# A change to a kernel

A Trainium2 kernel in raw Bass. Each change is traced through the code before it is run; then its result is given, and at the end why.

## The reference

~~~python
import numpy as np
import jax
import jax.numpy as jnp
def _softmax(x, axis=-1):
    return jax.nn.softmax(x, axis=axis)
def _gelu(x):
    return jax.nn.gelu(x, approximate=True)
def _silu(x):
    return jax.nn.silu(x)
def _sigmoid(x):
    return jax.nn.sigmoid(x)
def _layernorm(x, axis=-1, eps=1e-05):
    m = jnp.mean(x, axis=axis, keepdims=True)
    v = jnp.var(x, axis=axis, keepdims=True)
    return (x - m) / jnp.sqrt(v + eps)
def _scatter_add(tgt, idx, src, axis=0):
    return tgt.at[idx].add(src)
def _segment_sum(src, seg, n):
    return jax.ops.segment_sum(src, seg, n)
kernel_name = 'mk_gnn_resnorm_d2_gnn_r8_ef6e15'
def setup_inputs(seed: int=0):
    np.random.seed(seed)
    _w = jnp.asarray
    def _rec_inputs():
        import jax
        import jax.numpy as jnp
        _gk = jax.random.key(seed)
        x = -0.000202 + 1 * jax.random.normal(jax.random.fold_in(_gk, 1), (6250, 128), jnp.float32)
        _s = jax.random.randint(jax.random.fold_in(_gk, 2), (100000,), 0, 6250, jnp.int32)
        _d = jax.random.randint(jax.random.fold_in(_gk, 3), (100000,), 0, 6250, jnp.int32)
        _loop = jnp.arange(6250, dtype=jnp.int32)
        src = jnp.concatenate([_s, _d, _loop])
        dst = jnp.concatenate([_d, _s, _loop])
        _o = jnp.argsort(dst, stable=True)
        src = src[_o]
        dst = dst[_o]
        edge_type_8 = jax.random.randint(jax.random.fold_in(_gk, 13), (206250,), 0, 8, jnp.int32)
        edge_weight = jax.random.uniform(jax.random.fold_in(_gk, 14), (206250,), jnp.float32, 0.0, 0.999998)
        return (x, src, dst, edge_type_8, edge_weight)
    x, src, dst, edge_type_8, edge_weight = _rec_inputs()
    def _L0_gnn_setup():
        import jax, jax.numpy as jnp
        import numpy as np
        N_NODES = 6250
        N_EDGES = 100000
        IN_DIM = 128
        OUT_DIM = 128
        NUM_RELS = 8
        key = jax.random.key(seed)
        k_feat, k_rel, k_w, k_src, k_dst, k_rt = jax.random.split(key, 6)
        feat = jax.random.normal(k_feat, (N_NODES, IN_DIM), dtype=jnp.float32)
        limit = float(np.sqrt(6.0 / (IN_DIM + OUT_DIM)))
        rel_emb = jax.random.uniform(k_rel, (NUM_RELS, IN_DIM, OUT_DIM), dtype=jnp.float32, minval=-limit, maxval=limit)
        edge_weight = jax.random.uniform(k_w, (N_EDGES,), dtype=jnp.float32)
        src = jax.random.randint(k_src, (N_EDGES,), 0, N_NODES, dtype=jnp.int32)
        dst = jax.random.randint(k_dst, (N_EDGES,), 0, N_NODES, dtype=jnp.int32)
        rel_type = jax.random.randint(k_rt, (N_EDGES,), 0, NUM_RELS, dtype=jnp.int32)
        return {'feat': feat, 'rel_emb': rel_emb, 'edge_weight': edge_weight, 'src': src, 'dst': dst, 'rel_type': rel_type}
    _L0_gnn_all = _L0_gnn_setup()
    _L0_gnn_in = {k: v for k, v in _L0_gnn_all.items() if k in ('rel_emb',)}
    del _L0_gnn_all
    def _L1_gnn_setup():
        import jax, jax.numpy as jnp
        import numpy as np
        N_NODES = 6250
        N_EDGES = 100000
        DIM = 128
        BN_EPS = 1e-05
        key = jax.random.key(seed)
        ks = jax.random.split(key, 12)
        d = DIM
        s = 1.0 / np.sqrt(d)
        x = jax.random.normal(ks[0], (N_NODES, d), dtype=jnp.float32)
        edge_index = jax.random.randint(ks[1], (2, N_EDGES), 0, N_NODES, dtype=jnp.int64)
        W_msg = jax.random.uniform(ks[2], (d, d), jnp.float32, -s, s)
        b_msg = jax.random.uniform(ks[3], (d,), jnp.float32, -s, s)
        sa = 1.0 / np.sqrt(2 * d)
        W_att = jax.random.uniform(ks[4], (2 * d, 1), jnp.float32, -sa, sa)
        b_att = jax.random.uniform(ks[5], (1,), jnp.float32, -sa, sa)
        W_ih = jax.random.uniform(ks[6], (3 * d, d), jnp.float32, -s, s)
        b_ih = jax.random.uniform(ks[7], (3 * d,), jnp.float32, -s, s)
        W_hh = jax.random.uniform(ks[8], (3 * d, d), jnp.float32, -s, s)
        b_hh = jax.random.uniform(ks[9], (3 * d,), jnp.float32, -s, s)
        gamma = jnp.ones((d,), jnp.float32)
        beta = jnp.zeros((d,), jnp.float32)
        return {'x': x, 'edge_index': edge_index, 'W_msg': W_msg, 'b_msg': b_msg, 'W_att': W_att, 'b_att': b_att, 'W_ih': W_ih, 'b_ih': b_ih, 'W_hh': W_hh, 'b_hh': b_hh, 'gamma': gamma, 'beta': beta}
    _L1_gnn_all = _L1_gnn_setup()
    _L1_gnn_in = {k: v for k, v in _L1_gnn_all.items() if k in ('W_msg', 'b_msg', 'W_att', 'b_att', 'W_ih', 'b_ih', 'W_hh', 'b_hh', 'gamma', 'beta')}
    del _L1_gnn_all
    return {'x': x, 'src': src, 'dst': dst, 'edge_type_8': edge_type_8, 'edge_weight': edge_weight, 'L0_gnn_rel_emb': _L0_gnn_in['rel_emb'], 'L1_gnn_W_msg': _L1_gnn_in['W_msg'], 'L1_gnn_b_msg': _L1_gnn_in['b_msg'], 'L1_gnn_W_att': _L1_gnn_in['W_att'], 'L1_gnn_b_att': _L1_gnn_in['b_att'], 'L1_gnn_W_ih': _L1_gnn_in['W_ih'], 'L1_gnn_b_ih': _L1_gnn_in['b_ih'], 'L1_gnn_W_hh': _L1_gnn_in['W_hh'], 'L1_gnn_b_hh': _L1_gnn_in['b_hh'], 'L1_gnn_gamma': _L1_gnn_in['gamma'], 'L1_gnn_beta': _L1_gnn_in['beta']}
def reference(x, src, dst, edge_type_8, edge_weight, L0_gnn_rel_emb, L1_gnn_W_msg, L1_gnn_b_msg, L1_gnn_W_att, L1_gnn_b_att, L1_gnn_W_ih, L1_gnn_b_ih, L1_gnn_W_hh, L1_gnn_b_hh, L1_gnn_gamma, L1_gnn_beta):
    import jax
    import jax.numpy as jnp
    def _L0_gnn_ref(feat, rel_emb, edge_weight, src, dst, rel_type):
        import jax, jax.numpy as jnp
        import numpy as np
        N_NODES = 6250
        N_EDGES = 100000
        IN_DIM = 128
        OUT_DIM = 128
        NUM_RELS = 8
        src_feat = feat[src]
        num_rels = rel_emb.shape[0]
        msg = jnp.zeros((src_feat.shape[0], rel_emb.shape[2]), dtype=src_feat.dtype)
        for r in range(num_rels):
            mask = (rel_type == r)[:, None]
            msg = msg + jnp.where(mask, src_feat @ rel_emb[r], jnp.zeros((), dtype=src_feat.dtype))
        msg = msg * edge_weight[:, None]
        return jax.ops.segment_sum(msg, dst, num_segments=feat.shape[0])
    def _L1_gnn_ref(x, edge_index, W_msg, b_msg, W_att, b_att, W_ih, b_ih, W_hh, b_hh, gamma, beta):
        import jax, jax.numpy as jnp
        import numpy as np
        N_NODES = 6250
        N_EDGES = 100000
        DIM = 128
        BN_EPS = 1e-05
        num_nodes, d = x.shape
        src = edge_index[0]
        dst = edge_index[1]
        xs = x[src]
        xd = x[dst]
        att = jax.nn.sigmoid(xs @ W_att[:d] + xd @ W_att[d:] + b_att)
        messages = (xs @ W_msg + b_msg) * att
        aggregated = jax.ops.segment_sum(messages, dst, num_segments=num_nodes)
        gi = aggregated @ W_ih.T + b_ih
        gh = x @ W_hh.T + b_hh
        i_r, i_z, i_n = jnp.split(gi, 3, axis=1)
        h_r, h_z, h_n = jnp.split(gh, 3, axis=1)
        r = jax.nn.sigmoid(i_r + h_r)
        z = jax.nn.sigmoid(i_z + h_z)
        n = jnp.tanh(i_n + r * h_n)
        h_new = (1.0 - z) * n + z * x
        mean = jnp.mean(h_new, axis=0)
        var = jnp.var(h_new, axis=0)
        return gamma * (h_new - mean) * jax.lax.rsqrt(var + BN_EPS) + beta
    edge_index = jnp.stack([src, dst])
    x = _layernorm(x + _L0_gnn_ref(x, L0_gnn_rel_emb, edge_weight, src, dst, edge_type_8), axis=-1)
    x = _layernorm(x + _L1_gnn_ref(x, edge_index, L1_gnn_W_msg, L1_gnn_b_msg, L1_gnn_W_att, L1_gnn_b_att, L1_gnn_W_ih, L1_gnn_b_ih, L1_gnn_W_hh, L1_gnn_b_hh, L1_gnn_gamma, L1_gnn_beta), axis=-1)
    return x
_drawn_inputs = setup_inputs
def setup_inputs(seed=0):
    import zlib
    import numpy as np
    out = dict(_drawn_inputs(seed))
    spreads = {'L1_gnn_gamma': (1.0, 0.2), 'L1_gnn_beta': (0.0, 0.1)}
    factors = {'L1_gnn_b_ih': 4.217, 'L1_gnn_b_hh': 5.288}
    for name, (base, spread) in spreads.items():
        noise = np.random.default_rng([zlib.crc32(name.encode()), seed]).standard_normal(out[name].shape)
        drawn = base * np.exp(spread * noise) if base else spread * noise
        out[name] = jnp.asarray(drawn.astype(out[name].dtype))
    for name, factor in factors.items():
        out[name] = (out[name] * factor).astype(out[name].dtype)
    return out
~~~

## The kernel

This version passes the check below. Parts that the changes do not touch are left out, as marked.

~~~python
import concourse.bass as bass
from concourse import mybir
from contextlib import ExitStack
F32 = mybir.dt.float32
I32 = mybir.dt.int32
F16 = mybir.dt.float16
U32 = mybir.dt.uint32
ALU = mybir.AluOpType
ACT = mybir.ActivationFunctionType
AX = mybir.AxisListType
P = 128
NODES = 6250
FEAT = 128
RELS = 8
EDGES = 206250
EPS = 1e-5
TILES = 13
GROUP = TILES * P
GROUPS = -(-EDGES // GROUP)
LAST_EDGES = EDGES - (GROUPS - 1) * GROUP
SLOTS = 4
ROUNDS = GROUPS // SLOTS
WINDOW = 58
WINDOWS = -(-NODES // WINDOW)
BLOCKS = -(-NODES // P)
LAST_ROWS = NODES - (BLOCKS - 1) * P
PADDED = BLOCKS * P
SUM_COLS = PADDED + WINDOW
CHUNK = 448
CHUNKS = PADDED // CHUNK
MSG_ROW = FEAT + 1
MSG_ALL = FEAT + 2
PANEL = 8
PANELS = -(-GROUPS // PANEL)
LAST_PANEL = GROUPS - (PANELS - 1) * PANEL
CHUNK_BLOCKS = 7
COUNT_CHUNKS = BLOCKS // CHUNK_BLOCKS
BANK_BLOCKS = 8
BANKS = -(-BLOCKS // BANK_BLOCKS)
BANK_COLS = BANK_BLOCKS * WINDOW
PANEL_COLS = PANEL * WINDOW
TILE_WINDOW = 16
KEYS = BLOCKS * TILE_WINDOW
TILE_START = [min(max(round(P * NODES / EDGES * t) - 5, 0), WINDOW - TILE_WINDOW) for t in range(TILES)]
HOT_SLOTS = 4
WORDS = 6
ROWS_WORD = 4
COUNT_COLS = BLOCKS * WINDOW
NO_MATCH = -1.0
REL_TURN = 8
REL_TURNS = (BLOCKS - 1) // REL_TURN
BASE_TURN = 1
WORDS_TURN = 2
WORD_STORES = 4
QUAD = 4
QUAD_COLS = QUAD * P
QUADS = -(-BLOCKS // QUAD)
X1_BATCHES = ((0, 5), (5, 9), (9, QUADS))
AHEAD = X1_BATCHES[0][1]
OUT_BATCHES = ((0, 4), (4, 8), (8, 11), (11, QUADS))
assert TILE_START[-1] + TILE_WINDOW == WINDOW and PANELS % 2 == 0 and COUNT_CHUNKS * CHUNK_BLOCKS == BLOCKS
assert GROUPS % WORD_STORES == 0 and REL_TURNS * REL_TURN + 1 == BLOCKS and ROUNDS * SLOTS == GROUPS and (BLOCKS - 1) % 4 == 0 and CHUNKS * CHUNK == PADDED
def build(nc, x, src, dst, edge_type, edge_weight, rel_emb, w_msg, b_msg, w_att, b_att, w_ih, b_ih,
          w_hh, b_hh, gamma, beta, out):
    ctx = ExitStack()
    with ctx:
        def sb(name, shape, dt=F32):
            return ctx.enter_context(nc.sbuf_tensor(name, shape, dt))
        def sem(name):
            return ctx.enter_context(nc.semaphore(name))
        rel_table = nc.dram_tensor("rel_table", (NODES, RELS * FEAT), F32, kind="Internal").ap()
        rel_table_rows = rel_table.rearrange("n (r f) -> (n r) f", r=RELS)
        count_table = nc.dram_tensor("count_table", (GROUPS, P, COUNT_COLS), F16, kind="Internal").ap()
        edge_table = nc.dram_tensor("edge_table", (P, GROUPS * WORDS * TILES), I32, kind="Internal").ap()
        msg_table = nc.dram_tensor("msg_table", (NODES, MSG_ROW), F32, kind="Internal").ap()
        ident = sb("ident", [P, P])
# ... lines 77 to 95 left out
        nodes_t = node_space[:, 0:PADDED]
        sums_t = node_space[:, PADDED:]
        att_rows = sb("att_rows", [P, SUM_COLS])
        row_space = sb("row_space", [P, BLOCKS * MSG_ALL])
        node_rows = row_space[:, 0:PADDED]
# ... lines 101 to 151 left out
        psum = ctx.enter_context(nc.psum_tensor("psum", [P, 8, 512], F32))
# ... lines 153 to 187 left out
            def __init__(self, tag, slots):
                self.words_here = [sem(f"words_here_{tag}{s}") for s in range(slots)]
                self.rows_here = [sem(f"rows_here_{tag}{s}") for s in range(slots)]
                self.sigmoids_ready = sem(f"sigmoids_ready_{tag}")
                self.shifted = sem(f"shifted_{tag}")
                self.select_ready = sem(f"select_ready_{tag}")
                self.summed = sem(f"summed_{tag}")
                self.added = sem(f"added_{tag}")
# ... lines 196 to 227 left out
        n_input = sem("n_input")
# ... lines 229 to 236 left out
        y_scaled = sem("y_scaled")
        y_turned = sem("y_turned")
        y_copied = sem("y_copied")
        y_stats = sem("y_stats")
        out_dve = sem("out_dve")
# ... lines 242 to 244 left out
        def bank_width(c):
            return min(BANK_BLOCKS, BLOCKS - c * BANK_BLOCKS) * WINDOW
        def over_blocks(engine, body):
            with engine.Fori(0, (BLOCKS - 1) // 4) as r:
                for s in range(4):
                    body(r * 4 + s, r, s)
            body(BLOCKS - 1, (BLOCKS - 1) // 4, 0)
        def quad_blocks(q):
            return range(q * QUAD, min((q + 1) * QUAD, BLOCKS))
        def quad_cols(q):
            return slice(q * QUAD_COLS, min((q + 1) * QUAD_COLS, PADDED))
        def quad_width(q):
            return len(quad_blocks(q)) * P
        def quad_rows(array, q):
            rows = array[q * QUAD_COLS:min((q + 1) * QUAD_COLS, NODES), :]
            blocks = len(quad_blocks(q))
            return rows.rearrange("(b p) f -> p b f", b=blocks), P if blocks > 1 else LAST_ROWS
        def rel_turns(engine, body, first, end):
            with engine.Fori(first, end) as turn:
                for s in range(REL_TURN):
                    body(turn * REL_TURN + s, turn, s)
        def load_edges(engine, to, array, here):
            full = (GROUPS - 1) * GROUP
            engine.dma_start(to[0:GROUPS - 1, :],
                             array[0:full].rearrange("(g e) -> g e", e=GROUP)).then_inc(here, 16)
            engine.dma_start(to[GROUPS - 1:GROUPS, 0:LAST_EDGES],
                             array[full:EDGES].rearrange("(g e) -> g e", g=1)).then_inc(here, 16)
        def msg_block(i):
            return row_space[:, columns(i, MSG_ALL)]
        def columns(i, width):
            return slice(i * width, (i + 1) * width) if isinstance(i, int) else bass.ds(i * width, width)
        def by_case(engine, windows_fit, every):
            case_value = engine.value_load(case_i[0:1, 0:1], min_val=0, max_val=1)
            with engine.If(case_value < 1):
                windows_fit()
            with engine.Else():
                every()
        def over_panels(engine, body):
            with engine.Fori(0, PANELS // 2 - 1) as turn:
                for parity in range(2):
                    body(turn * 2 + parity, turn, parity, PANEL)
            body(PANELS - 2, PANELS // 2 - 1, 0, PANEL)
            body(PANELS - 1, PANELS // 2 - 1, 1, LAST_PANEL)
        WORD_COLS = WORDS * TILES
        def load_words(sp, g, s, here):
            sp.dma_start(words[:, s, :, :].rearrange("p w t -> p (w t)"),
                         edge_table[:, columns(g, WORD_COLS)]).then_inc(here, 16)
        @block.sync
        def _(sp):
            def load_x(turn, half):
                first = turn * REL_TURN + half * 4
                sp.wait_ge(x_turned, first + 4)
                sp.dma_start(x_slots[:, half * 4:half * 4 + 4, :],
                             x[bass.ds(first * P, 4 * P), :].rearrange("(b p) f -> p b f", b=4))\
                  .then_inc(x_here[half], 16)
            def store_rows(i, turn, s):
                sp.wait_ge(rel_copied, i + 3)
                rows = LAST_ROWS if isinstance(i, int) and i == BLOCKS - 1 else P
                sp.dma_start(rel_table[bass.ds(i * P, rows), :], table_slots[0:rows, s % 4, :])\
                  .then_inc(rel_stored[s % 4], 16)
# ... lines 305 to 323 left out
            def words_layer0():
                with sp.Fori(0, ROUNDS) as r:
                    for s in range(SLOTS):
                        g = r * SLOTS + s
                        sp.wait_ge(one_window.added, g + 1)
                        load_words(sp, g, s, one_window.words_here[s])
            def words_all(layer):
                sems = all_windows[layer]
                def run():
                    with sp.Fori(0, GROUPS) as g:
                        sp.wait_ge(sems.added, g * WINDOWS + 1)
                        load_words(sp, g, 0, sems.words_here[0])
                return run
            by_case(sp, words_layer0, words_all(0))
            def counts_layer1():
                for s in range(2):
                    sp.wait_ge(counts_stored[s], 16 * (2 * ROUNDS + 1))
                def load_counts(k, turn, parity, groups):
                    for c in range(COUNT_CHUNKS):
                        sp.wait_ge(factors_ready, k * BLOCKS + (c + 1) * CHUNK_BLOCKS)
                        cols = slice(c * CHUNK_BLOCKS * WINDOW, (c + 1) * CHUNK_BLOCKS * WINDOW)
                        counts_from = count_table[bass.ds(k * PANEL, groups), :, cols]
                        sp.dma_start(counts[:, c, 0:groups, :], counts_from.rearrange("g p n -> p g n"))\
                          .then_inc(counts_here[c], 16)
                over_panels(sp, load_counts)
            def tables_layer1():
                sp.wait_ge(msg_biased, QUADS)
                def store_messages(i, r, s):
                    rows = LAST_ROWS if isinstance(i, int) and i == BLOCKS - 1 else P
                    sp.dma_start(msg_table[bass.ds(i * P, rows), :], msg_block(i)[0:rows, 0:MSG_ROW])\
                      .then_inc(msg_stored[s], 16)
                over_blocks(sp, store_messages)
                words_all(1)()
            by_case(sp, counts_layer1, tables_layer1)
            for q in range(QUADS):
                sp.wait_ge(out_dve, q + 1)
                sp.wait_ge(out_act, min(q + 1, QUADS - 1))
                to, partitions = quad_rows(out, q)
                sp.dma_start(to, node_rows[0:partitions, quad_cols(q)].rearrange("p (b f) -> p b f", f=FEAT))\
                  .then_inc(out_stored, 16)
            sp.wait_ge(out_stored, 16 * QUADS)
        @block.gpsimd
        def _(pool):
            pool.memset(ident[:, :], 0.0).then_inc(ident_made, 1)
            pool.memset(ones[:, :], 1.0).then_inc(consts_made, 1)
            pool.memset(eps[:, :], EPS).then_inc(consts_made, 1)
# ... lines 370 to 388 left out
            pool.dma_start(w_hh_rows[:, :, :], w_hh.rearrange("(g p) f -> p g f", p=P)).then_inc(weights_here, 16)
            pool.dma_start(b_ih_c[:, :], b_ih.rearrange("(g p) -> p g", p=P), allow_slow_non_contiguous=True).then_inc(weights_here, 16)
            pool.dma_start(b_hh_c[:, :], b_hh.rearrange("(g p) -> p g", p=P), allow_slow_non_contiguous=True).then_inc(weights_here, 16)
            pool.dma_start(gamma_c[:, :], gamma.rearrange("(p a) -> p a", a=1)).then_inc(weights_here, 16)
            pool.dma_start(beta_c[:, :], beta.rearrange("(p a) -> p a", a=1)).then_inc(weights_here, 16)
# ... lines 394 to 409 left out
            pool.wait_ge(words_stored, 16 * WORD_STORES)
            pool.memset(sums_t[:, :], 0.0).then_inc(sums_clear, 1)
            def gather_group(table, width, plane, s, rows_here):
                pool.sem_inc(gathers_begun, 1)
                for t in range(TILES):
                    pool.indirect_dma_start(
                        out=gathered[:, s, t, 0:width], out_offset=None, in_=table,
                        in_offset=bass.IndirectOffsetOnAxis(ap=words[:, s, plane, t:t + 1].bitcast(U32),
                                                            axis=0)).then_inc(rows_here, 16)
            def gather_layer0():
                sems = one_window
                with pool.Fori(0, ROUNDS) as r:
                    for s in range(SLOTS):
                        pool.wait_ge(sems.words_here[s], (r + 1) * 16)
                        gather_group(rel_table_rows, FEAT, ROWS_WORD, s, sems.rows_here[s])
            def gather_all(layer, table, width):
                sems = all_windows[layer]
                def run():
                    with pool.Fori(0, GROUPS) as g:
                        pool.wait_ge(sems.words_here[0], (g + 1) * 16)
                        gather_group(table, width, ROWS_WORD + layer, 0, sems.rows_here[0])
                return run
# ... lines 432 to 436 left out
            def clear_sums(q):
                pool.wait_ge(rows_added, q + 3)
                last_col = SUM_COLS if q == QUADS - 1 else quad_cols(q).stop
                pool.memset(sums_t[:, q * QUAD_COLS:last_col], 0.0).then_inc(sums_clear, 1)
            def bias_messages(q):
                blocks = quad_blocks(q)
                pool.wait_ge(msg_copied, blocks[-1] // 2 + 3)
                rows = row_space[:, blocks[0] * MSG_ALL:(blocks[-1] + 1) * MSG_ALL]\
                    .rearrange("p (b m) -> p b m", b=len(blocks))
                pool.tensor_add(rows, rows, table_bias[:, :].rearrange("p (b m) -> p b m", b=1)
                                .broadcast_to((P, len(blocks), MSG_ALL))).then_inc(msg_biased, 1)
# ... lines 448 to 453 left out
            def q_windows():
                def fill(k, turn, parity, groups):
                    pool.wait_ge(sigmoids_ready, (k + 1) * BLOCKS)
                    for i in range(groups):
                        base = pool.value_load(base_row[0:1, bass.ds(k * PANEL + PANEL + i, 1)], min_val=0,
                                               max_val=NODES - 1)
                        last = pool.tensor_copy(q_panel[:, parity, i * WINDOW:(i + 1) * WINDOW],
                                                att_rows[:, bass.ds(base, WINDOW)])
                    last.then_inc(q_ready, 1)
                pool.wait_ge(att_copied, QUADS + 2)
                pool.wait_ge(att_end_clear, 1)
                over_panels(pool, fill)
            def gather_messages():
                for s in range(4):
                    pool.wait_ge(msg_stored[s], 16 * ((BLOCKS - 1) // 4 + (2 if s == 0 else 1)))
                gather_all(1, msg_table, MSG_ROW)()
            by_case(pool, q_windows, gather_messages)
        @block.scalar
        def _(act):
# ... lines 473 to 483 left out
            def copy_xt(i, turn, s):
                act.wait_ge(x_turned, i + 9)
                act.wait_ge(rel_mm, i + 1)
                nc.scalar.activation(xt_slots[:, s % 2, :], psum[:, 2 + s % 2, 0:P], ACT.Copy)\
                  .then_inc(xt_copied, 1)
            def evacuate(i, turn, s):
                act.wait_ge(rel_mm, i + 3)
                act.wait_ge(rel_stored[s % 4], (turn * 2 + s // 4 + 1) * 16)
                nc.scalar.activation(table_slots[:, s % 4, :].rearrange("p (h m) -> p h m", h=2),
                                     psum[:, 4 + 2 * (s % 2):6 + 2 * (s % 2), :], ACT.Copy)\
                  .then_inc(rel_copied, 1)
            def both(i, turn, s):
                copy_xt(i + 1, turn, (s + 1) % REL_TURN)
                evacuate(i, turn, s)
            copy_xt(0, 0, 0)
            rel_turns(act, both, 0, WORDS_TURN)
            for t in range(TILES):
                act.wait_ge(edges_turned, t + 1)
                nc.scalar.activation(
                    edge_words[:, :, ROWS_WORD:WORDS, t].rearrange("p g w -> p w g"),
                    psum[:, 2 + t % 2, 0:256].rearrange("p (w g) -> p w g", w=2)[:, :, 0:GROUPS],
                    ACT.Copy).then_inc(words_act, 1)
            rel_turns(act, both, WORDS_TURN, REL_TURNS)
            evacuate(BLOCKS - 1, REL_TURNS, 0)
# ... lines 508 to 521 left out
            def nothing():
                act.nop()
# ... lines 524 to 533 left out
            def deviations(n, batch):
                blocks = slice(batch[0] * QUAD, min(batch[1] * QUAD, BLOCKS))
                act.wait_ge(norm_step[n], 5)
                nc.scalar.activation(norm[:, 5, blocks], norm[:, 4, blocks], ACT.Sqrt, bias=eps[:, 0:1])\
                  .then_inc(std_ready[n], 1)
            def copy_att(q):
                act.wait_ge(att_mm, q + 1)
                nc.scalar.activation(att_rows[:, quad_cols(q)], psum[:, 6 + q % 2, 0:quad_width(q)], ACT.Copy)\
                  .then_inc(att_copied, 1)
            def copy_messages(q):
                for i in quad_blocks(q)[::2]:
                    act.wait_ge(msg_mm, i // 2 + 1)
                    cols = min(2, BLOCKS - i) * MSG_ALL
                    nc.scalar.activation(row_space[:, i * MSG_ALL:i * MSG_ALL + cols],
                                         psum[:, 4 + i // 2 % 2, 0:cols], ACT.Copy).then_inc(msg_copied, 1)
            for q in range(QUADS):
                for n, batch in enumerate(X1_BATCHES):
# ... lines 551 to 558 left out
            copy_att(QUADS - 1)
            act.wait_ge(att_copied, QUADS + 2)
            act.wait_ge(att_end_clear, 1)
            def sigmoids_layer1():
                act.wait_ge(msg_biased, QUADS)
                def squash(k, turn, parity, groups):
                    act.wait_ge(q_ready, k + 1)
                    for b in range(BLOCKS):
                        act.wait_ge(factors_used, k * BLOCKS + b + 1)
                        nc.scalar.activation(factors[:, b % CHUNK_BLOCKS, 0:groups * WINDOW],
                                             q_panel[:, parity, 0:groups * WINDOW], ACT.Sigmoid,
                                             bias=msg_rows[:, b, FEAT:MSG_ROW]).then_inc(sigmoids_ready, 1)
                over_panels(act, squash)
            def sigmoids_all():
                sems = all_windows[1]
                with act.Fori(0, GROUPS) as g:
                    with act.Fori(0, WINDOWS) as w:
                        act.wait_ge(sems.rows_here[0], (g + 1) * (16 * TILES))
                        act.wait_ge(sems.added, g * WINDOWS + w + 1)
                        for t in range(TILES):
                            last = nc.scalar.activation(
                                select[:, 0, t, :], att_rows[:, bass.ds(w * WINDOW, WINDOW)],
                                ACT.Sigmoid, bias=gathered[:, 0, t, FEAT:MSG_ROW])
                        last.then_inc(sems.sigmoids_ready, 1)
            by_case(act, sigmoids_layer1, sigmoids_all)
            def gates(j, half):
                act.wait_ge(gates_mm, j + 1)
                act.wait_ge(h_ready, j + 1)
                for gate in range(2):
                    nc.scalar.activation(gru[:, half, gate, :], psum[:, 4 * half + gate, 0:CHUNK],
                                         ACT.Sigmoid, bias=gate_bias[:, gate:gate + 1]).then_inc(rz_ready, 1)
                act.wait_ge(n_input, j + 3)
                nc.scalar.activation(gru[:, half, 3, :], gru[:, half, 2, :], ACT.Tanh, bias=b_ih_c[:, 2:3])\
                  .then_inc(n_ready, 1)
            with act.Fori(0, CHUNKS // 2) as r:
                for half in (1, 0):
                    gates(r * 2 + 1 - half, half)
            act.wait_ge(bn_step, 1)
            nc.scalar.activation(bn[:, 2:3], bn[:, 1:2], ACT.Sqrt, bias=eps[:, 0:1]).then_inc(bn_std, 1)
            act.wait_ge(bn_ready, 1)
            def scale_h(q):
                nc.scalar.activation(sums_t[:, quad_cols(q)], sums_t[:, quad_cols(q)], ACT.Identity,
                                     bias=bn[:, 6:7], scale=bn[:, 4:5]).then_inc(y_scaled, 1)
            def out_rows(n):
                first, end = OUT_BATCHES[n]
                deviations(len(X1_BATCHES) + n, OUT_BATCHES[n])
                act.wait_ge(norm_step[len(X1_BATCHES) + n], 7)
                for q in range(first, end):
                    for i in quad_blocks(q)[1::2]:
                        last = nc.scalar.activation(node_rows[:, columns(i, P)], node_rows[:, columns(i, P)],
                                                    ACT.Identity, bias=norm[:, 1, i:i + 1],
                                                    scale=norm[:, 6, i:i + 1])
                    if len(quad_blocks(q)) > 1:
                        last.then_inc(out_act, 1)
            scale_h(0)
            scale_h(1)
            for q in range(QUADS):
                if q + 2 < QUADS:
                    scale_h(q + 2)
                act.wait_ge(y_turned, q + 1)
                nc.scalar.activation(node_rows[:, quad_cols(q)], psum[:, q % 4, 0:quad_width(q)], ACT.Copy)\
                  .then_inc(y_copied, 1)
                for n, (first, end) in enumerate(OUT_BATCHES):
                    if q == min(end + 1, QUADS - 1):
                        out_rows(n)
        @block.tensor
        def _(pe):
            pe.sem_inc(rel_mm, 2)
            pe.sem_inc(x_turned, REL_TURN)
            pe.sem_inc(one_window.summed, 2)
            pe.sem_inc(hot_used, HOT_SLOTS)
            pe.sem_inc(factors_used, CHUNK_BLOCKS)
            def turn_x(i, turn, s):
                pe.wait_ge(x_here[s // 4], (turn + 1) * 16)
                pe.wait_ge(xt_copied, i + 1)
                nc.tensor.transpose(psum[:, 2 + s % 2, 0:P], x_slots[:, s, :], ident[:, :])\
                  .then_inc(x_turned, 1)
            def multiply_x(i, turn, s):
                pe.wait_ge(xt_copied, i + 3)
                pe.wait_ge(rel_copied, i + 1)
                for half in range(2):
                    last = nc.tensor.matmul(psum[:, 4 + 2 * (s % 2) + half, :], xt_slots[:, s % 2, :],
                                            rel_w[:, 4 * half:4 * half + 4, :].rearrange("p r o -> p (r o)"),
                                            start=True, stop=True)
                last.then_inc(rel_mm, 1)
            def both(i, turn, s):
                turn_x(i + 1, turn + (s + 1) // REL_TURN, (s + 1) % REL_TURN)
                multiply_x(i, turn, s)
# ... lines 647 to 652 left out
            for n in range(2):
                last = nc.tensor.matmul(psum[:, 0, n * GROUPS:(n + 1) * GROUPS], ones[0:GROUPS, :],
                                        diag[0:GROUPS, n, :], start=True, stop=True)
            last.then_inc(base_spread, 1)
            rel_turns(pe, both, BASE_TURN, WORDS_TURN)
# ... lines 658 to 683 left out
            def sum_group(s, half, bank, sems):
                for t in range(TILES):
                    last = nc.tensor.matmul(psum[:, bank, 0:WINDOW], gathered[:, s, t, 0:FEAT],
                                            select[:, half, t, :], start=(t == 0), stop=(t == TILES - 1))
                last.then_inc(sems.summed, 1)
# ... lines 689 to 701 left out
            def count_tile(t, slot):
                for c in range(BANKS):
                    blocks = min(BANK_BLOCKS, BLOCKS - c * BANK_BLOCKS)
                    to = psum[:, 1 + c, 0:BANK_COLS].rearrange("p (h w) -> p h w", h=BANK_BLOCKS)
                    keys = slice(c * BANK_BLOCKS * TILE_WINDOW, (c * BANK_BLOCKS + blocks) * TILE_WINDOW)
                    last = nc.tensor.matmul(
                        to[:, 0:blocks, TILE_START[t]:TILE_START[t] + TILE_WINDOW], lo_hot[:, slot, :],
                        key_hot[:, slot, keys].rearrange("p (h w) -> p h w", h=blocks),
                        start=(t == 0), stop=(t == TILES - 1), skip_group_check=True)
                last.then_inc(hot_used, 1)
            def products_layer1():
                pe.wait_ge(msg_biased, QUADS)
                def multiply(k, turn, parity, groups):
                    pe.wait_ge(panel_added, k * PANEL + 1)
                    for b in range(BLOCKS):
                        pe.wait_ge(factors_ready, (k + 1) * BLOCKS + b + 1)
                        nc.tensor.matmul(psum[:, parity, 0:groups * WINDOW], msg_rows[:, b, 0:FEAT],
                                         factors[:, b % CHUNK_BLOCKS, 0:groups * WINDOW],
                                         start=(b == 0), stop=(b == BLOCKS - 1)).then_inc(factors_used, 1)
                over_panels(pe, multiply)
            def sum_all(layer):
                sems = all_windows[layer]
                def run():
                    with pe.Fori(0, GROUPS) as g:
                        with pe.Fori(0, WINDOWS) as w:
                            pe.wait_ge(sems.rows_here[0], (g + 1) * (16 * TILES))
                            pe.wait_ge(sems.select_ready, g * WINDOWS + w + 1)
                            sum_group(0, 0, 0, sems)
                return run
            by_case(pe, products_layer0, sum_all(0))
            def turn_quad(q, bank, blocks_from):
                for n, i in enumerate(quad_blocks(q)):
                    last = nc.tensor.transpose(psum[:, bank, n * P:(n + 1) * P],
                                               blocks_from[:, columns(i, P)], ident[:, :])
                return last
            pe.wait_ge(sweep_done[0], 2)
            def turn_sums(q):
                pe.wait_ge(rows_added, q + 1)
                turn_quad(q, q % 2, sums_t).then_inc(sums_turned, 1)
            def multiply_x1(q):
                pe.wait_ge(x1_copied, q + 3)
                pe.wait_ge(att_copied, q + 1)
                nc.tensor.matmul(psum[:, 6 + q % 2, 0:quad_width(q)], att_dst_rep[:, :],
                                 nodes_t[:, quad_cols(q)], start=True, stop=True).then_inc(att_mm, 1)
                for i in quad_blocks(q):
                    pair = i // 2
                    if i % 2 == 0:
                        pe.wait_ge(msg_copied, pair + 1)
                    last = nc.tensor.matmul(
                        psum[:, 4 + pair % 2, i % 2 * MSG_ALL:(i % 2 + 1) * MSG_ALL],
                        nodes_t[:, columns(i, P)], table_w[:, :], start=True, stop=True)
                    if i % 2 == 1 or i == BLOCKS - 1:
                        last.then_inc(msg_mm, 1)
            pe.wait_ge(rep_ready, 1)
            for q in range(AHEAD):
                turn_sums(q)
            for q in range(QUADS):
                if q + AHEAD < QUADS:
                    turn_sums(q + AHEAD)
                pe.wait_ge(x1_rows_ready, q + 1)
                pe.wait_ge(x1_copied, q + 1)
                turn_quad(q, 2 + q % 2, node_rows).then_inc(x1_turned, 1)
                if q >= 1:
                    multiply_x1(q - 1)
            multiply_x1(QUADS - 1)
            by_case(pe, products_layer1, sum_all(1))
            def gate_products(j, half, first):
                pe.wait_ge(n_input, j + 1)
                cols = bass.ds(j * CHUNK, CHUNK)
                for gate in range(3):
                    nc.tensor.matmul(psum[:, 4 * half + gate, 0:CHUNK], w_hh_t[:, gate, :], nodes_t[:, cols],
                                     start=True, stop=(gate == 2))
                if first:
                    pe.wait_ge(sweep_done[1], 1)
                for gate in range(2):
                    nc.tensor.matmul(psum[:, 4 * half + gate, 0:CHUNK], w_ih_t[:, gate, :], sums_t[:, cols],
                                     start=False, stop=True)
                nc.tensor.matmul(psum[:, 4 * half + 3, 0:CHUNK], w_ih_t[:, 2, :], sums_t[:, cols],
                                 start=True, stop=True).then_inc(gates_mm, 1)
            gate_products(0, 1, True)
            gate_products(1, 0, False)
            with pe.Fori(1, CHUNKS // 2) as r:
                for half in (1, 0):
                    gate_products(r * 2 + 1 - half, half, False)
            for q in range(QUADS):
                pe.wait_ge(y_scaled, q + 1)
                pe.wait_ge(y_copied, q + 1)
                for n, i in enumerate(quad_blocks(q)):
                    to = psum[:, q % 4, n * P:(n + 1) * P]
                    nc.tensor.matmul(to, nodes_t[:, columns(i, P)], ident[:, :], start=True, stop=False)
                    last = nc.tensor.matmul(to, sums_t[:, columns(i, P)], ident[:, :], start=False, stop=True)
                last.then_inc(y_turned, 1)
        @block.vector
        def _(dve):
            v = nc.vector
            dve.sem_inc(rows_added, 2)
            dve.sem_inc(msg_copied, 2)
            dve.sem_inc(att_copied, 2)
            dve.sem_inc(h_ready, 2)
            dve.sem_inc(n_input, 2)
            dve.sem_inc(y_copied, 4)
            dve.sem_inc(one_window.select_ready, 2)
            dve.sem_inc(one_window.added, SLOTS)
            dve.sem_inc(factors_ready, BLOCKS)
            dve.sem_inc(panel_added, 1)
            for layer in range(2):
                dve.sem_inc(all_windows[layer].added, 1)
            tail = slice(LAST_EDGES, GROUP)
            v.memset(x_rows[:, (QUADS - 1) * QUAD_COLS:PADDED], 0.0).then_inc(x_pads_clear, 1)
            v.memset(table_bias[:, MSG_ROW:MSG_ALL], 0.0).then_inc(bias_clear, 1)
            v.memset(raw_dst_big.bitcast(I32)[96:P, tail], 1 << 20).then_inc(pads_set, 1)
            v.memset(raw_dst.bitcast(I32)[96:P, tail], int(NO_MATCH)).then_inc(pads_set, 1)
            v.memset(raw_src[96:P, tail], 0.0).then_inc(pads_set, 1)
            v.memset(raw_type[96:P, tail], 0.0).then_inc(pads_set, 1)
            v.memset(raw_weight[96:P, tail], 0.0).then_inc(pads_set, 1)
            g = slice(0, GROUPS)
            steps = [0]
            def step(*instructions):
                for instruction in instructions:
                    instruction.then_inc(prep_step, 1)
                steps[0] += len(instructions)
                dve.wait_ge(prep_step, steps[0])
            def tiles(raw):
                return raw[g, :].rearrange("g (t e) -> g t e", t=TILES)
            starts = tile_starts[g, :]
            dve.wait_ge(dst_here, 4 * 16)
# ... lines 828 to 838 left out
            dve.wait_ge(ident_made, 2)
            v.tensor_scalar(diag[g, 0, :], ident[g, g], group_lo, None, ALU.mult).then_inc(diag_ready, 1)
            v.tensor_scalar(diag[g, 1, :], ident[g, g], miss[g, TILES:TILES + 1], None, ALU.mult)\
             .then_inc(diag_ready, 1)
# ... lines 843 to 884 left out
            def select_tile(layer, t, s, half, places):
                if layer == 0:
                    return v.tensor_scalar(select[:, half, t, :], window_iota[:, :], places[:, t:t + 1],
                                           words_f[:, s, 1, t:t + 1], ALU.is_equal, ALU.mult)
                return v.scalar_tensor_tensor(select[:, half, t, :], window_iota[:, :], places[:, t:t + 1],
                                              select[:, half, t, :], ALU.is_equal, ALU.mult)
            def add_window(entry, columns_from, added, done):
                base = dve.value_load(base_row[0:1, bass.ds(entry, 1)], min_val=0, max_val=NODES - 1)
                dve.wait_ge(added, done)
                to = sums_t[:, bass.ds(base, WINDOW)]
                v.tensor_add(to, to, columns_from).then_inc(added, 1)
            def layer0():
                sems = one_window
                def select_group(g, r, s):
                    dve.wait_ge(sems.words_here[s], (r + 1) * 16)
                    dve.wait_ge(sems.summed, g + 1)
                    for t in range(TILES):
                        last = select_tile(0, t, s, s % 2, words_f[:, s, 0, :])
                    last.then_inc(sems.select_ready, 1)
                def group(g, r, s, select_next):
                    if select_next:
                        select_group(g + 1, r + (s + 1) // SLOTS, (s + 1) % SLOTS)
                    for t in range(TILES):
                        slot = (s * TILES + t) % HOT_SLOTS
                        dve.wait_ge(hot_used, g * TILES + t + 1)
                        v.tensor_scalar(key_hot[:, slot, :], key_iota, words_f[:, s, 2, t:t + 1],
                                        None, ALU.is_equal)
                        v.tensor_scalar(lo_hot[:, slot, :], key_iota[:, 0:P],
                                        words_f[:, s, 3, t:t + 1], None, ALU.is_equal).then_inc(hot_ready, 1)
                    dve.wait_ge(sems.summed, g + 3)
                    add_window(g + PANEL, psum[:, 0, 0:WINDOW], sems.added, g + SLOTS)
# ... lines 916 to 924 left out
                def scale(k, turn, parity, groups):
                    for b in range(BLOCKS):
                        c = b // CHUNK_BLOCKS
                        factor = factors[:, b % CHUNK_BLOCKS, 0:groups * WINDOW]\
                            .rearrange("p (g w) -> p g w", g=groups)
                        cols = slice(b % CHUNK_BLOCKS * WINDOW, (b % CHUNK_BLOCKS + 1) * WINDOW)
                        if b % CHUNK_BLOCKS == 0:
                            dve.wait_ge(counts_here[c], (k + 1) * 16)
                        dve.wait_ge(sigmoids_ready, (k + 2) * BLOCKS + b + 1)
                        v.tensor_mul(factor, factor, counts[:, c, 0:groups, cols]).then_inc(factors_ready, 1)
                        if b in range(3, 3 + 2 * PANEL, 2):
                            add_before(k, (b - 3) // 2, 1 - parity)
                def add_before(k, i, bank):
                    if i == 0:
                        dve.wait_ge(factors_used, k * BLOCKS + CHUNK_BLOCKS)
                    add_window(k * PANEL + i, psum[:, bank, i * WINDOW:(i + 1) * WINDOW], panel_added,
                               k * PANEL + i + 1)
# ... lines 942 to 944 left out
            def sweep_all(layer):
                sems = all_windows[layer]
                def run():
                    with dve.Fori(0, GROUPS) as g:
                        with dve.Fori(0, WINDOWS) as w:
# ... lines 950 to 962 left out
                            to = sums_t[:, bass.ds(w * WINDOW, WINDOW)]
                            v.tensor_add(to, to, psum[:, 0, 0:WINDOW]).then_inc(sems.added, 1)
                return run
            dve.wait_ge(consts_cast, 3)
# ... lines 967 to 969 left out
            def quad_stats(q, done):
                for i in quad_blocks(q):
                    last = v.bn_stats(stats[:, i, :], node_rows[:, columns(i, P)])
                last.then_inc(done, 1)
            def add_rows(q):
                dve.wait_ge(sums_turned, q + 1)
                v.tensor_add(node_rows[:, quad_cols(q)], x_rows[:, quad_cols(q)],
                             psum[:, q % 2, 0:quad_width(q)]).then_inc(rows_added, 1)
                dve.wait_ge(rows_added, q + 3)
                quad_stats(q, row_stats)
            def normalisers(n, first, end, quads_done):
                sems = norm_step[n]
                b = slice(first * QUAD, min(end * QUAD, BLOCKS))
                dve.wait_ge(quads_done, end)
                v.tensor_add(norm[:, 1, b], stats[:, b, 1], stats[:, b, 4]).then_inc(sems, 1)
                v.tensor_sub(norm[:, 2, b], stats[:, b, 1], stats[:, b, 4]).then_inc(sems, 1)
                v.tensor_add(norm[:, 3, b], stats[:, b, 2], stats[:, b, 5]).then_inc(sems, 1)
                dve.wait_ge(sems, 3)
                v.tensor_scalar(norm[:, 0, b], norm[:, 1, b], 0.5, None, ALU.mult)
                v.tensor_scalar(norm[:, 3, b], norm[:, 3, b], 1.0 / FEAT, None, ALU.mult)
                v.scalar_tensor_tensor(norm[:, 7, b], norm[:, 2, b], 0.25, norm[:, 2, b], ALU.mult, ALU.mult)\
                 .then_inc(sems, 1)
                dve.wait_ge(sems, 4)
                v.tensor_add(norm[:, 4, b], norm[:, 7, b], norm[:, 3, b]).then_inc(sems, 1)
                dve.wait_ge(std_ready[n], 1)
                v.reciprocal(norm[:, 6, b], norm[:, 5, b]).then_inc(sems, 1)
                dve.wait_ge(sems, 6)
                v.scalar_tensor_tensor(norm[:, 1, b], norm[:, 0, b], -1.0, norm[:, 6, b], ALU.mult, ALU.mult)\
                 .then_inc(sems, 1)
            def x1_rows(q):
                for i in quad_blocks(q):
                    last = v.tensor_scalar(node_rows[:, columns(i, P)], node_rows[:, columns(i, P)],
                                           norm[:, 0, i:i + 1], norm[:, 6, i:i + 1],
                                           ALU.subtract, ALU.mult)
                last.then_inc(x1_rows_ready, 1)
# ... lines 1005 to 1015 left out
            v.memset(att_rows[:, PADDED:SUM_COLS], 0.0).then_inc(att_end_clear, 1)
            dve.wait_ge(sums_clear, 1 + QUADS)
            by_case(dve, layer1, sweep_all(1))
            dve.drain().then_inc(sweep_done[1], 1)
            def input_gate(j, half):
                slot = gru[:, half, :, :]
                dve.wait_ge(rz_ready, j * 2 + 2)
                v.scalar_tensor_tensor(slot[:, 4, :], psum[:, 4 * half + 2, 0:CHUNK], b_hh_c[:, 2:3],
                                       slot[:, 0, :], ALU.add, ALU.mult).then_inc(n_step, 1)
                dve.wait_ge(n_step, j + 1)
                v.tensor_add(slot[:, 2, :], slot[:, 4, :], psum[:, 4 * half + 3, 0:CHUNK]).then_inc(n_input, 1)
            def update(j, half, valid):
                cols = bass.ds(j * CHUNK, CHUNK)
                slot = gru[:, half, :, :]
                dve.wait_ge(n_ready, j + 1)
                v.tensor_sub(slot[:, 5, :], nodes_t[:, cols], slot[:, 3, :]).then_inc(h_step, 1)
                dve.wait_ge(h_step, j * 2 + 1)
                v.tensor_mul(slot[:, 5, :], slot[:, 5, :], slot[:, 1, :]).then_inc(h_step, 1)
                dve.wait_ge(h_step, j * 2 + 2)
                v.tensor_add(sums_t[:, cols], slot[:, 5, :], slot[:, 3, :]).then_inc(h_ready, 1)
                dve.wait_ge(h_ready, j + 3)
                v.bn_stats(bn_stats[:, columns(j, 1), :].rearrange("p i s -> p (i s)"),
                           sums_t[:, bass.ds(j * CHUNK, valid)]).then_inc(h_stats, 1)
            input_gate(0, 1)
            with dve.Fori(0, CHUNKS // 2 - 1) as r:
                for half in (1, 0):
                    input_gate(r * 2 + 2 - half, 1 - half)
                    update(r * 2 + 1 - half, half, CHUNK)
            input_gate(CHUNKS - 1, 0)
            update(CHUNKS - 2, 1, CHUNK)
            update(CHUNKS - 1, 0, NODES - (CHUNKS - 1) * CHUNK)
            dve.wait_ge(h_stats, CHUNKS)
            v.bn_aggr(bn[:, 0:2], bn_stats[:, :, :].rearrange("p j s -> p (j s)")).then_inc(bn_step, 1)
            dve.wait_ge(bn_std, 1)
            v.reciprocal(bn[:, 3:4], bn[:, 2:3]).then_inc(bn_step, 1)
            dve.wait_ge(bn_step, 2)
            v.tensor_mul(bn[:, 4:5], bn[:, 3:4], gamma_c[:, :]).then_inc(bn_step, 1)
            dve.wait_ge(bn_step, 3)
            v.tensor_mul(bn[:, 5:6], bn[:, 0:1], bn[:, 4:5]).then_inc(bn_step, 1)
            dve.wait_ge(bn_step, 4)
            v.tensor_sub(bn[:, 6:7], beta_c[:, :], bn[:, 5:6]).then_inc(bn_ready, 1)
            for n, (first, end) in enumerate(OUT_BATCHES):
                for q in range(first, end):
                    dve.wait_ge(y_copied, q + 5)
                    quad_stats(q, y_stats)
                normalisers(len(X1_BATCHES) + n, first, end, y_stats)
                dve.wait_ge(norm_step[len(X1_BATCHES) + n], 7)
                for q in range(first, end):
                    for i in quad_blocks(q)[::2]:
                        last = v.tensor_scalar(node_rows[:, columns(i, P)], node_rows[:, columns(i, P)],
                                               norm[:, 0, i:i + 1], norm[:, 6, i:i + 1],
                                               ALU.subtract, ALU.mult)
                    last.then_inc(out_dve, 1)
INPUTS = ["x", "src", "dst", "edge_type_8", "edge_weight", "L0_gnn_rel_emb", "L1_gnn_W_msg",
          "L1_gnn_b_msg", "L1_gnn_W_att", "L1_gnn_b_att", "L1_gnn_W_ih", "L1_gnn_b_ih",
          "L1_gnn_W_hh", "L1_gnn_b_hh", "L1_gnn_gamma", "L1_gnn_beta"]
def kernel(**inputs):
    import numpy as np
    import concourse.bacc as bacc
    from concourse import mybir as mb
    from concourse.bass_utils import run_bass_kernel_spmd
    nc = bacc.Bacc("TRN2", target_bir_lowering=False, num_devices=1)
    arrays, args = {}, []
    for name in INPUTS:
        a = np.ascontiguousarray(inputs[name])
        arrays[f"in_{name}"] = a
        args.append(nc.dram_tensor(f"in_{name}", a.shape, mb.dt.from_np(a.dtype), kind="ExternalInput").ap())
    out = nc.dram_tensor("out", (NODES, FEAT), F32, kind="ExternalOutput").ap()
    build(nc, *args, out)
    result = run_bass_kernel_spmd(nc, [arrays], core_ids=[0])
    return result.results[0]["out"]
~~~

## The check

Each version is built for the chip and then run in the instruction-level simulator with its race detector on. The run must end, and the outputs must be finite and agree with the reference within bounds. A version can fail by a data race, a semaphore race, a deadlock, NaN or inf, wrong values, a read of memory that it has not written, or a refusal by the build. The simulator fills memory that was never written with NaN and refuses most reads of bytes that still belong to an earlier tile.

## Change 1, to the kernel above

~~~diff
--- before.py
+++ after.py
@@ -269,6 +269,8 @@
                              array[0:full].rearrange("(g e) -> g e", e=GROUP)).then_inc(here, 16)
             engine.dma_start(to[GROUPS - 1:GROUPS, 0:LAST_EDGES],
                              array[full:EDGES].rearrange("(g e) -> g e", g=1)).then_inc(here, 16)
+        def y_bank(q):
+            return (q + 4) % 8
         def msg_block(i):
             return row_space[:, columns(i, MSG_ALL)]
         def columns(i, width):
@@ -616,7 +618,7 @@
                 if q + 2 < QUADS:
                     scale_h(q + 2)
                 act.wait_ge(y_turned, q + 1)
-                nc.scalar.activation(node_rows[:, quad_cols(q)], psum[:, q % 4, 0:quad_width(q)], ACT.Copy)\
+                nc.scalar.activation(node_rows[:, quad_cols(q)], psum[:, y_bank(q), 0:quad_width(q)], ACT.Copy)\
                   .then_inc(y_copied, 1)
                 for n, (first, end) in enumerate(OUT_BATCHES):
                     if q == min(end + 1, QUADS - 1):
@@ -783,14 +785,22 @@
             with pe.Fori(1, CHUNKS // 2) as r:
                 for half in (1, 0):
                     gate_products(r * 2 + 1 - half, half, False)
+            def y_part(q, blocks_from, first):
+                for n, i in enumerate(quad_blocks(q)):
+                    last = nc.tensor.matmul(psum[:, y_bank(q), n * P:(n + 1) * P], blocks_from[:, columns(i, P)],
+                                            ident[:, :], start=(first and n == 0), stop=not first,
+                                            skip_group_check=True)
+                return last
+            for q in range(8):
+                if q % 4 == 0:
+                    pe.wait_ge(n_input, CHUNKS + 1 + q // 4)
+                y_part(q, nodes_t, True)
             for q in range(QUADS):
                 pe.wait_ge(y_scaled, q + 1)
-                pe.wait_ge(y_copied, q + 1)
-                for n, i in enumerate(quad_blocks(q)):
-                    to = psum[:, q % 4, n * P:(n + 1) * P]
-                    nc.tensor.matmul(to, nodes_t[:, columns(i, P)], ident[:, :], start=True, stop=False)
-                    last = nc.tensor.matmul(to, sums_t[:, columns(i, P)], ident[:, :], start=False, stop=True)
-                last.then_inc(y_turned, 1)
+                y_part(q, sums_t, False).then_inc(y_turned, 1)
+                if 8 <= q + 6 < QUADS:
+                    pe.wait_ge(y_copied, q - 1)
+                    y_part(q + 6, nodes_t, True)
         @block.vector
         def _(dve):
             v = nc.vector
@@ -799,7 +809,6 @@
             dve.sem_inc(att_copied, 2)
             dve.sem_inc(h_ready, 2)
             dve.sem_inc(n_input, 2)
-            dve.sem_inc(y_copied, 4)
             dve.sem_inc(one_window.select_ready, 2)
             dve.sem_inc(one_window.added, SLOTS)
             dve.sem_inc(factors_ready, BLOCKS)
@@ -1056,7 +1065,7 @@
             v.tensor_sub(bn[:, 6:7], beta_c[:, :], bn[:, 5:6]).then_inc(bn_ready, 1)
             for n, (first, end) in enumerate(OUT_BATCHES):
                 for q in range(first, end):
-                    dve.wait_ge(y_copied, q + 5)
+                    dve.wait_ge(y_copied, q + 1)
                     quad_stats(q, y_stats)
                 normalisers(len(X1_BATCHES) + n, first, end, y_stats)
                 dve.wait_ge(norm_step[len(X1_BATCHES) + n], 7)
~~~

### Trace

1. The diff, hunk by hunk.
 - New helper `y_bank(q)` returns `(q + 4) % 8` and touches PSUM bank numbers only.
 - The ACT copy into `node_rows` reads `psum[:, y_bank(q), ...]` instead of `psum[:, q % 4, ...]`.
 - PE gets `y_part(q, blocks_from, first)`, a prologue over quads 0..7 with waits on `n_input`, and a loop with `y_scaled`, `y_turned` and a moved `y_copied` wait. The per-block start/stop pairs go.
 - DVE loses `dve.sem_inc(y_copied, 4)`.
 - The DVE wait `y_copied, q + 5` becomes `q + 1`.

2. Constants. BLOCKS = ceil(6250/128) = 49, PADDED = 6272, QUADS = 13 (quad 12 holds block 48 alone), CHUNKS = 14. `y_bank` for q = 0..12 gives 4,5,6,7,0,1,2,3,4,5,6,7,0. The widest quad is 512 fp32 columns, exactly one 2 KiB bank, so no matmul crosses a bank.

3. Do the GRU gates still use banks 4..7 when prologue quads 0..3 write them? Chunk j uses half 1 (banks 4..7) when even and half 0 (banks 0..3) when odd. The last half-1 chunk is j = 12, the last half-0 chunk j = 13. `n_input` starts at 2 from `dve.sem_inc(n_input, 2)`. DVE runs `input_gate(0, 1)`, then for r = 0..5 chunks 2r+1 and 2r+2, then chunk 13. That is 14 increments in ascending j, leaving the value at j + 3 after chunk j. Chunk 12 gives 15 and chunk 13 gives 16. The prologue waits `CHUNKS + 1 + q // 4`: 15 at q = 0, 16 at q = 4. The numbers match the halves.

4. Does `n_input` cover every reader of the four banks? For chunk 12, ACT reads banks 4 and 5 in two sigmoids, each incrementing `rz_ready`; DVE waits `rz_ready >= 26` before `input_gate(12)` begins. DVE then reads bank 6 (`4 * half + 2`), increments `n_step`, waits `n_step >= 13`, and reads bank 7 in the `tensor_add` that itself increments `n_input`. ACT's Tanh reads `gru`, not PSUM. At value 15 all four banks have been read. The same holds for chunk 13 with `rz_ready >= 28` and value 16. While PE writes banks 4..7 for quads 0..3, chunk 13's readers are in banks 0..3, so no bank is shared by two engines.

5. Can the prologue waits hang? PE has already issued `gate_products(13, 0)`, whose last matmul gives `gates_mm` = 14. ACT's gate 13 needs `h_ready >= 14`, reached by 2 plus updates 0..11. Update 11 is in the trip r = 5, before `input_gate(13)`. None of these needs anything later on PE. No cycle here.

6. Operands of the early matmuls. `nodes_t` was complete before `gate_products` read it across all columns, and the printed tail only reads it again (DVE's `tensor_sub` in `update`). `scale_h` rewrites `sums_t`, not `nodes_t`, which is the separate slice `node_space[:, 0:PADDED]`. The prologue reads no `sums_t`, so moving it before `y_scaled` exposes no half-scaled data. The column range of block 48 reaches 6272, within PADDED, and the old code read it too, with its padding rows landing only in output rows beyond `LAST_ROWS`.

7. Does one `start` per bank compute the right sum? For q = 0: n = 0 has start True, which clears the bits of the whole bank across all four quadrants (M = 128), and writes columns 0..127. n = 1, 2, 3 have start False on columns whose bits are now clear; the Trainium skill on PSUM says such a write overwrites and sets the bit. So leftovers of chunk 12 in bank 4 are replaced, not added to. Later `y_part(0, sums_t, False)` has start False for all n, on columns with bits set, so it adds. Result: nodes + scaled sums for each block, as before. A start in n = 1 would have been harmless, but a start on the sums pass would not; `start=(first and n == 0)` gives False there.

8. Could another start clear a bank between its nodes pass and its sums pass? Eight quads are open at once, each in its own bank. While quads 0..7 are open, the next starts are quad 8 (bank 4) issued after the sums of q = 2, and bank 4's quad 0 sums were already issued. `start` touches only its own bank. For quad 12, bank 0: quad 4's sums were issued at q = 4, and quad 12's nodes at q = 6. No open group is cleared.

9. Does `stop=True` on block 0 of the sums pass disturb blocks 1..3? The PSUM page says `last_mm` behaves as flag 0 and leaves the bits. Group bookkeeping is bypassed by `skip_group_check=True`, as `count_tile` already does while it sends start-False matmuls to columns its first tile never wrote in that bank. What remains unseen is only how groups with partial stops are tracked.

10. Bank reuse in the loop. `if 8 <= q + 6 < QUADS` holds for q = 2..6, giving quads 8..12. With the prologue's 0..7, every quad gets exactly one nodes pass. Bank of q + 6 is (q + 10) % 8 = y_bank(q - 2). Its only reader is ACT's copy q - 2, after which `y_copied` = q - 1, now counted from zero. The wait is `q - 1`: q = 2 waits 1 (copy 0 done), q = 4 waits 3 (copy 2), q = 6 waits 5 (copy 4, bank 0). Exact, neither loose nor short.

11. Removed block: the old `y_copied >= q + 1` wait protected banks modulo 4. Do quads 3..7 lack protection now? Their banks' first use is guarded by step 3, and their sums pass goes to a bank nobody has been told to read yet: ACT reads quad q only after `y_turned >= q + 1`. The increment rides on the last sums matmul, and matmuls complete in program order, so all four blocks and the earlier nodes pass are in. Nodes passes carry no increment, so `y_turned` cannot be raised early.

12. Loop liveness. ACT issues `scale_h(0)`, `scale_h(1)`, then `scale_h(q + 2)` before waiting `y_turned q + 1`. PE at q = 2 needs `y_scaled` 3, given on ACT's trip 0 before its wait, then `y_copied` 1, which needs `y_turned` 1. PE at q = 6 needs copy 4 done. ACT's first `out_rows` is at q = 5 after copy 5, waiting on DVE for quads 0..3, which needs `y_copied` 4. The second is at q = 9; the last two are at q = 12 after copy 12. DVE needs nothing from PE beyond the copies. It terminates.

13. DVE side: `wait_ge(y_copied, q + 1)` means copies 0..q are done, since ACT alone increments it in its strict FIFO. It replaces 4 + q + 1 under the old seed. With the seed gone, a wait can be met by only one set of increments. The printed code has three users of `y_copied` and all agree. Some parts are left out, notably within `layer1` and `sweep_all`; nothing is assumed of them.

14. Legality: matmul inputs are fp32 in SBUF, output fp32 in PSUM, 128 columns; the ACT read is a plain bank slice. `y_bank` is defined ahead of all blocks and always gets a Python integer.

15. Weighing. No fault was found. The riskiest new access is the nodes pass of quads 0..3 into banks 4..7 while chunk 13 is still being processed; `pe.wait_ge(n_input, CHUNKS + 1 + q // 4)` closes it at exactly 15. Next is bank reuse, closed by `pe.wait_ge(y_copied, q - 1)`. The residue is the unseen group bookkeeping. The forecast is a pass.

Verdict before the run: it passes the check (chance of passing: 94 in 100).

### Result

The version passed the check.

## Why change 1 passed

A near version gave wrong values:

~~~text
output 0 (6250, 128): relative error 3.106e-01 (under 2e-2 is asked for); farthest at (3370, 35): 1.617112636566162 for -0.893342912197113
~~~

From that version to this one:

~~~diff
--- before.py
+++ after.py
@@ -789,5 +789,6 @@
                 for n, i in enumerate(quad_blocks(q)):
                     last = nc.tensor.matmul(psum[:, y_bank(q), n * P:(n + 1) * P], blocks_from[:, columns(i, P)],
-                                            ident[:, :], start=first, stop=not first, skip_group_check=True)
+                                            ident[:, :], start=(first and n == 0), stop=not first,
+                                            skip_group_check=True)
                 return last
             for q in range(8):
~~~

The fragile place is the gap between the two passes of `y_part`. A start clears the written-bits of the whole 2 KiB bank on the quadrants written, not just its own 128 columns (a rule of the Trainium skill's PSUM page).

The nodes pass fills a bank with up to four blocks, and the `sums_t` pass adds to them later with start false. `start=(first and n == 0)` clears the bank once. Blocks 1 to 3 then overwrite on clear bits and set them, so all bits stand when the sums arrive.

The near version had `start=first`, so each block's start cleared its neighbours' bits. After block 3 only its own columns were set. The sums pass then overwrote blocks 0 to 2, losing their `nodes_t` term, and added only in block 3.

The reported (3370, 35) fits: row 3370 is in block 26, quad 6, n = 2. The message does not name the bits; the differing line does. The per-block damage is computed here, not run.

The old loop put start in every block safely, because each block's sums matmul followed its own start at once, before the next block's start.

On a chip. No chip run of this version is shown, and a pass in the simulator leaves that open.

The trace in hindsight. The forecast was right. The first half of step 7 decided it: one start, then overwrites on clear bits, then adds. Step 7 is false where it says "A start in n = 1 would have been harmless": that start clears the bits of block 0's columns, and the later sums pass overwrites block 0. The near version, with a start in every block, shows wrong values with relative error 3.106e-01. The counts 15 and 16 on `n_input` and the reuse wait `q - 1` recount correctly. The result settles the doubt of steps 9 and 15 about group bookkeeping for the simulator.

To carry over. When accumulation into several column blocks of one PSUM bank is split into separate passes, check that no start falls in that bank after the first block's write and before the last adding pass.
